# Redistribution of loads and stores over the DMA-issuing engines, and a separate completion signal for the sign product of the last layer

A Trainium2 kernel in raw Bass, reviewed for correctness before it was run.

## The reference

~~~python
import numpy as np
import jax
import jax.numpy as jnp
def _softmax(x, axis=-1):
    return jax.nn.softmax(x, axis=axis)
def _gelu(x):
    return jax.nn.gelu(x, approximate=True)
def _silu(x):
    return jax.nn.silu(x)
def _sigmoid(x):
    return jax.nn.sigmoid(x)
def _layernorm(x, axis=-1, eps=1e-05):
    m = jnp.mean(x, axis=axis, keepdims=True)
    v = jnp.var(x, axis=axis, keepdims=True)
    return (x - m) / jnp.sqrt(v + eps)
def _scatter_add(tgt, idx, src, axis=0):
    return tgt.at[idx].add(src)
def _segment_sum(src, seg, n):
    return jax.ops.segment_sum(src, seg, n)
kernel_name = 'mk_cond_resid_d4_seqx_r8_a96619'
def setup_inputs(seed: int=0):
    np.random.seed(seed)
    _w = jnp.asarray
    def _rec_inputs():
        import jax
        import jax.numpy as jnp
        _rk = jax.random.key(seed)
        x = -0.000125 + 0.9999 * jax.random.normal(jax.random.fold_in(_rk, 1), (8, 128, 512), jnp.float32)
        _lenS = 128 - jax.random.randint(jax.random.fold_in(_rk, 7), (8,), 0, max(1, 128 // 4) + 1, jnp.int32)
        _lenS2 = 128 - jax.random.randint(jax.random.fold_in(_rk, 8), (8,), 0, max(1, 128 // 4) + 1, jnp.int32)
        itok_B_6_15 = jax.random.randint(jax.random.fold_in(_rk, 11), (8,), 6, 16, jnp.int32)
        itok_B_3_7 = jax.random.randint(jax.random.fold_in(_rk, 12), (8,), 3, 8, jnp.int32)
        itok_B_1_14 = jax.random.randint(jax.random.fold_in(_rk, 13), (8,), 1, 15, jnp.int32)
        condB_coeff = 0.00219231 + 0.0100837 * jax.random.normal(jax.random.fold_in(_rk, 14), (8,), jnp.float32)
        _validS = jnp.arange(128)[None, :] < _lenS[:, None]
        _validS2 = jnp.arange(128)[None, :] < _lenS2[:, None]
        _causal = jnp.tril(jnp.ones((128, 128), dtype=bool))
        mask_Bx4096x4096_ik1 = jnp.where(jnp.ones((8, 512, 512), dtype=bool), 1, 0).astype(jnp.int32)
        return (x, itok_B_6_15, itok_B_3_7, itok_B_1_14, condB_coeff, mask_Bx4096x4096_ik1)
    x, itok_B_6_15, itok_B_3_7, itok_B_1_14, condB_coeff, mask_Bx4096x4096_ik1 = _rec_inputs()
    def _L0_cond_setup():
        import jax, jax.numpy as jnp
        import numpy as np
        B, S, D_IN, D_OUT = (4, 256, 512, 512)
        RANK, MAX_LORAS = (16, 32)
        key = jax.random.key(seed)
        ks = jax.random.split(key, 6)
        x = jax.random.normal(ks[0], (B, S, D_IN), dtype=jnp.float32)
        adapter_ids = jax.random.randint(ks[1], (B,), 0, MAX_LORAS)
        base_weight = jax.random.normal(ks[2], (D_OUT, D_IN), dtype=jnp.float32) * D_IN ** (-0.5)
        base_bias = jax.random.normal(ks[3], (D_OUT,), dtype=jnp.float32) * 0.01
        lora_A_w = jax.random.normal(ks[4], (MAX_LORAS, RANK, D_IN), dtype=jnp.float32) * D_IN ** (-0.5)
        lora_B_w = jax.random.normal(ks[5], (MAX_LORAS, D_OUT, RANK), dtype=jnp.float32) * RANK ** (-0.5)
        return {'x': x, 'adapter_ids': adapter_ids, 'base_weight': base_weight, 'base_bias': base_bias, 'lora_A_w': lora_A_w, 'lora_B_w': lora_B_w}
    _L0_cond_all = _L0_cond_setup()
    _L0_cond_in = {k: v for k, v in _L0_cond_all.items() if k in ('base_weight', 'base_bias', 'lora_A_w', 'lora_B_w')}
    del _L0_cond_all
    def _L1_cond_setup():
        import jax, jax.numpy as jnp
        import numpy as np
        MAX_LORAS, OUT, IN = (8, 512, 512)
        B, S = (4, 256)
        key = jax.random.key(seed)
        k1, k2, k3 = jax.random.split(key, 3)
        x = jax.random.normal(k1, (B, S, IN), dtype=jnp.float32)
        weight = jax.random.normal(k2, (MAX_LORAS, OUT, IN), dtype=jnp.float32) * 0.02
        adapter_ids = jax.random.randint(k3, (B,), 0, MAX_LORAS, dtype=jnp.int32)
        return {'x': x, 'weight': weight, 'adapter_ids': adapter_ids}
    _L1_cond_all = _L1_cond_setup()
    _L1_cond_in = {k: v for k, v in _L1_cond_all.items() if k in ('weight',)}
    del _L1_cond_all
    def _L2_cond_setup():
        import jax, jax.numpy as jnp
        import numpy as np
        B, S, D_IN = (8, 256, 512)
        A, D_OUT = (16, 512)
        key = jax.random.key(seed)
        k1, k2, k3 = jax.random.split(key, 3)
        x = jax.random.normal(k1, (B, S, D_IN), dtype=jnp.float32)
        weight = jax.random.normal(k2, (A, D_OUT, D_IN), dtype=jnp.float32) * 0.02
        adapter_ids = jax.random.randint(k3, (B,), 0, A, dtype=jnp.int64)
        return {'x': x, 'weight': weight, 'adapter_ids': adapter_ids}
    _L2_cond_all = _L2_cond_setup()
    _L2_cond_in = {k: v for k, v in _L2_cond_all.items() if k in ('weight',)}
    del _L2_cond_all
    def _L3_cond_setup():
        import jax, jax.numpy as jnp
        import numpy as np
        B, S, D_IN, D_OUT = (4, 64, 512, 512)
        key = jax.random.key(seed)
        k1, k2, k3, k4, k5 = jax.random.split(key, 5)
        hidden_states = jax.random.normal(k1, (B, S, D_IN), dtype=jnp.float32)
        W = jax.random.normal(k2, (D_OUT, D_IN), dtype=jnp.float32) * 0.02
        b = jax.random.normal(k3, (D_OUT,), dtype=jnp.float32) * 0.02
        coeff = jax.random.normal(k4, (B,), dtype=jnp.float32) * 0.01
        mask = jax.random.randint(k5, (B, D_IN, D_OUT), 0, 2, dtype=jnp.int32)
        return {'hidden_states': hidden_states, 'W': W, 'b': b, 'coeff': coeff, 'mask': mask}
    _L3_cond_all = _L3_cond_setup()
    _L3_cond_in = {k: v for k, v in _L3_cond_all.items() if k in ('W', 'b')}
    del _L3_cond_all
    return {'x': x, 'itok_B_6_15': itok_B_6_15, 'itok_B_3_7': itok_B_3_7, 'itok_B_1_14': itok_B_1_14, 'condB_coeff': condB_coeff, 'mask_Bx4096x4096_ik1': mask_Bx4096x4096_ik1, 'L0_cond_base_weight': _L0_cond_in['base_weight'], 'L0_cond_base_bias': _L0_cond_in['base_bias'], 'L0_cond_lora_A_w': _L0_cond_in['lora_A_w'], 'L0_cond_lora_B_w': _L0_cond_in['lora_B_w'], 'L1_cond_weight': _L1_cond_in['weight'], 'L2_cond_weight': _L2_cond_in['weight'], 'L3_cond_W': _L3_cond_in['W'], 'L3_cond_b': _L3_cond_in['b']}
def reference(x, itok_B_6_15, itok_B_3_7, itok_B_1_14, condB_coeff, mask_Bx4096x4096_ik1, L0_cond_base_weight, L0_cond_base_bias, L0_cond_lora_A_w, L0_cond_lora_B_w, L1_cond_weight, L2_cond_weight, L3_cond_W, L3_cond_b):
    import jax
    import jax.numpy as jnp
    def _L0_cond_ref(x, adapter_ids, base_weight, base_bias, lora_A_w, lora_B_w):
        import jax, jax.numpy as jnp
        import numpy as np
        B, S, D_IN, D_OUT = (4, 256, 512, 512)
        RANK, MAX_LORAS = (16, 32)
        result = jnp.einsum('bsd,od->bso', x, base_weight) + base_bias
        A = lora_A_w[adapter_ids]
        Bw = lora_B_w[adapter_ids]
        h = jnp.einsum('bsd,brd->bsr', x, A)
        lora_out = jnp.einsum('bsr,bor->bso', h, Bw)
        result = result + lora_out
        return result.astype(x.dtype)
    def _L1_cond_ref(x, weight, adapter_ids):
        import jax, jax.numpy as jnp
        import numpy as np
        MAX_LORAS, OUT, IN = (8, 512, 512)
        B, S = (4, 256)
        w = weight[adapter_ids]
        return jnp.einsum('bsi,boi->bso', x, w)
    def _L2_cond_ref(x, weight, adapter_ids):
        import jax, jax.numpy as jnp
        import numpy as np
        B, S, D_IN = (8, 256, 512)
        A, D_OUT = (16, 512)
        w = weight[adapter_ids]
        return jnp.einsum('bij,bkj->bik', x, w)
    def _L3_cond_ref(hidden_states, W, b, coeff, mask):
        import jax, jax.numpy as jnp
        import numpy as np
        B, S, D_IN, D_OUT = (4, 64, 512, 512)
        output = jnp.einsum('bsi,oi->bso', hidden_states, W) + b
        sign = (2 * mask - 1).astype(hidden_states.dtype)
        diff = jnp.einsum('bsi,bio->bso', hidden_states, sign)
        return output + diff * coeff[:, None, None]
    x = x + _L0_cond_ref(x, itok_B_6_15, L0_cond_base_weight, L0_cond_base_bias, L0_cond_lora_A_w, L0_cond_lora_B_w)
    x = x + _L1_cond_ref(x, L1_cond_weight, itok_B_3_7)
    x = x + _L2_cond_ref(x, L2_cond_weight, itok_B_1_14)
    x = x + _L3_cond_ref(x, L3_cond_W, L3_cond_b, condB_coeff, mask_Bx4096x4096_ik1)
    return x
_drawn_inputs = setup_inputs
def setup_inputs(seed=0):
    import zlib
    import numpy as np
    out = dict(_drawn_inputs(seed))
    spreads = {}
    factors = {'L0_cond_base_bias': 8.0, 'L3_cond_b': 7.066}
    for name, (base, spread) in spreads.items():
        noise = np.random.default_rng([zlib.crc32(name.encode()), seed]).standard_normal(out[name].shape)
        drawn = base * np.exp(spread * noise) if base else spread * noise
        out[name] = jnp.asarray(drawn.astype(out[name].dtype))
    for name, factor in factors.items():
        out[name] = (out[name] * factor).astype(out[name].dtype)
    return out
~~~

## The kernel before

This version passed the check below.

~~~python
from contextlib import ExitStack
import concourse.bass as bass
from concourse import mybir
ALU = mybir.AluOpType
ACT = mybir.ActivationFunctionType
F32 = mybir.dt.float32
F32R = mybir.dt.float32r
I32 = mybir.dt.int32
P = 128
Q = 32
def adapter_chain(nc, x, ids_lora, ids_w1, ids_w2, coeff, mask, base_w, base_b, lora_a, lora_b, w1, w2, w3, b3, out):
    NB, S, D = x.shape
    C = D // P
    R = lora_a.shape[1]
    KB = D // Q
    assert S == P and D == P * C and 2 * R == Q and R * C <= P
    ctx = ExitStack()
    with ctx:
        def sb(name, shape, dt=F32):
            return ctx.enter_context(nc.sbuf_tensor(name, shape, dt))
        def ps(name, shape):
            return ctx.enter_context(nc.psum_tensor(name, shape, F32))
        def sem(name):
            return ctx.enter_context(nc.semaphore(name))
        ident = sb("ident", [P, P])
        ids = sb("ids", [1, 3 * NB], I32)
        coeff_all = sb("coeff_all", [P, NB])
        bias_row = sb("bias_row", [1, 2 * D])
        bias_hi = sb("bias_hi", [1, 2 * D], F32R)
        bias_lo = sb("bias_lo", [1, 2 * D], F32R)
        ones2 = sb("ones2", [2, P], F32R)
        bias3 = sb("bias3", [2, D], F32R)
        base_raw = sb("base_raw", [P, C, D])
        w3_raw = sb("w3_raw", [P, C, D])
        base_hi = sb("base_hi", [P, C, D], F32R)
        base_lo = sb("base_lo", [P, C, D], F32R)
        w3_hi = sb("w3_hi", [P, C, D], F32R)
        w3_lo = sb("w3_lo", [P, C, D], F32R)
        w1_raw = sb("w1_raw", [P, KB, P])
        w2_raw = sb("w2_raw", [P, KB, P])
        w1_t = sb("w1_t", [P, C, D])
        w2_t = sb("w2_t", [P, C, D])
        w1_hi = sb("w1_hi", [P, C, D], F32R)
        w1_lo = sb("w1_lo", [P, C, D], F32R)
        w2_hi = sb("w2_hi", [P, C, D], F32R)
        w2_lo = sb("w2_lo", [P, C, D], F32R)
        mask_raw = sb("mask_raw", [P, C * D], I32)
        sign = sb("sign", [P, C, D], F32R)
        a_raw = sb("a_raw", [R, D])
        lora_at = sb("lora_at", [P, C, 3, 2 * R], F32R)
        b_raw = sb("b_raw", [3 * Q, KB, R])
        b_t = sb("b_t", [3 * Q, D])
        h_stack = sb("h_stack", [P, S], F32R)
        b_stack = sb("b_stack", [P, D], F32R)
        x_n = [sb(f"x{l}_n", [P, D]) for l in range(4)]
        x_hi = [sb(f"x{l}_hi", [P, C, S], F32R) for l in range(4)]
        x_lo = [sb(f"x{l}_lo", [P, C, S], F32R) for l in range(4)]
        diff = sb("diff", [P, D])
        y_n = sb("y_n", [P, D])
        ps_31 = ps("ps_31", [P, D])
        ps_sign = ps("ps_sign", [P, D])
        ps_20 = ps("ps_20", [P, D])
        ps_xt = [ps(f"ps_xt{k}", [P, C, S]) for k in range(2)]
        ps_lora = ps("ps_lora", [P, 512])
        ps_wt = [ps(f"ps_wt{k}", [P, C, P]) for k in range(2)]
        ps_h = ps_lora[0:3 * 2 * R, 0:S]
        ps_at = ps_lora[:, S:S + C * R].rearrange("p (c r) -> p c r", c=C)
        ids_ld = sem("ids_ld")
        small_ld = sem("small_ld")
        bias_put = sem("bias_put")
        base_ld = [sem(f"base_ld{k}") for k in range(C)]
        w3_ld = sem("w3_ld")
        x_ld = sem("x_ld")
        a_ld = sem("a_ld")
        b_ld = sem("b_ld")
        w1_ld = sem("w1_ld")
        w2_ld = sem("w2_ld")
        mask_ld = sem("mask_ld")
        y_st = sem("y_st")
        ident_zero = sem("ident_zero")
        ident_ok = sem("ident_ok")
        ones_ok = sem("ones_ok")
        bias_hi_ok = sem("bias_hi_ok")
        bias_lo_ok = sem("bias_lo_ok")
        diag_ok = sem("diag_ok")
        shared_tp = sem("shared_tp")
        shared_hi = sem("shared_hi")
        shared_lo = sem("shared_lo")
        x_tp = [sem(f"x{l}_tp") for l in range(4)]
        x_hi_ok = [sem(f"x{l}_hi_ok") for l in range(4)]
        x_lo_ok = [sem(f"x{l}_lo_ok") for l in range(4)]
        x_ok = [None] + [sem(f"x{l}_ok") for l in range(1, 4)]
        mm = [sem(f"mm{l}") for l in range(4)]
        a_tp = sem("a_tp")
        a_hi_ok = sem("a_hi_ok")
        a_lo_ok = sem("a_lo_ok")
        h_mm = sem("h_mm")
        h_hi_ok = sem("h_hi_ok")
        h_lo_ok = sem("h_lo_ok")
        b_tp = sem("b_tp")
        b_hi_ok = sem("b_hi_ok")
        b_lo_ok = sem("b_lo_ok")
        w1_tp = sem("w1_tp")
        w2_tp = sem("w2_tp")
        w1_hi_ok = sem("w1_hi_ok")
        w2_hi_ok = sem("w2_hi_ok")
        w1_lo_ok = sem("w1_lo_ok")
        w2_lo_ok = sem("w2_lo_ok")
        sign_ok = sem("sign_ok")
        diff_ok = sem("diff_ok")
        y_ok = sem("y_ok")
        LAST = NB + 3
        LOOP = (4, NB)
        def run_steps(eng, step):
            for t in range(LOOP[0]):
                step(t, [0 <= t - l < NB for l in range(4)])
            with eng.Fori(*LOOP) as t:
                step(t, [True] * 4)
            for t in range(LOOP[1], LAST):
                step(t, [0 <= t - l < NB for l in range(4)])
        def after(eng, s, n):
            if not isinstance(n, int) or n > 0:
                eng.wait_ge(s, n)
        halves = [(h * C // 2, (h + 1) * C // 2) for h in range(2)]
        block = ctx.enter_context(nc.Block())
        @block.sync
        def _(sp):
            def load_shared(dst, src, k, s):
                sp.dma_start(dst[:, k, :], src[k * P:(k + 1) * P, :]).then_inc(s, 16)
            sp.dma_start(x_n[0][:], x[0]).then_inc(x_ld, 16)
            for k in range(C):
                load_shared(base_raw, base_w, k, base_ld[k])
            for k, v in enumerate((ids_lora, ids_w1, ids_w2)):
                sp.dma_start(ids[:, k * NB:(k + 1) * NB], v.rearrange("(a b) -> a b", a=1)).then_inc(ids_ld, 16)
            for k, v in enumerate((base_b, b3)):
                sp.dma_start(bias_row[:, k * D:(k + 1) * D], v.rearrange("(a b) -> a b", a=1)).then_inc(small_ld, 16)
            sp.dma_start(coeff_all[:], coeff.rearrange("(a b) -> a b", a=1).broadcast_to([P, NB])).then_inc(small_ld, 16)
            sp.wait_ge(ids_ld, 3 * 16)
            def load_adapter(dst, weights, k, t, s):
                i = sp.value_load(ids[0:1, bass.ds(t + k * NB, 1)], min_val=0, max_val=weights.shape[0] - 1)
                for q in range(P // Q):
                    src = weights[bass.ds(i, 1), :, q * P:(q + 1) * P]
                    sp.dma_start(dst[q * Q:(q + 1) * Q], src.rearrange("a (k r) i -> (a r) k i", r=Q)).then_inc(s, 16)
            def step(t, on):
                if on[0]:
                    if not isinstance(t, int) or t > 0:
                        after(sp, x_tp[0], t)
                        sp.dma_start(x_n[0][:], x[bass.ds(t, 1)].rearrange("a s d -> (a s) d")).then_inc(x_ld, 16)
                    i = sp.value_load(ids[0:1, bass.ds(t, 1)], min_val=0, max_val=lora_a.shape[0] - 1)
                    after(sp, a_tp, t)
                    sp.dma_start(a_raw[:], lora_a[bass.ds(i, 1)].rearrange("a r d -> (a r) d")).then_inc(a_ld, 16)
                    after(sp, b_tp, t)
                    for q in range(3):
                        sp.dma_start(b_raw[q * Q:(q + 1) * Q],
                                     lora_b[bass.ds(i, 1)].rearrange("a (p k) r -> (a p) k r", k=KB)).then_inc(b_ld, 16)
                    after(sp, w1_tp, t * C)
                    load_adapter(w1_raw, w1, 1, t, w1_ld)
                    after(sp, w2_tp, t * C)
                    load_adapter(w2_raw, w2, 2, t, w2_ld)
                    if isinstance(t, int) and t == 0:
                        sp.wait_ge(bias_lo_ok, 1)
                        for dst, src in ((b_stack[3 * Q:3 * Q + 1], bias_hi[:, 0:D]), (b_stack[3 * Q + 1:3 * Q + 2], bias_lo[:, 0:D]),
                                         (bias3[0:1], bias_hi[:, D:2 * D]), (bias3[1:2], bias_lo[:, D:2 * D])):
                            sp.dma_start(dst.bitcast(F32), src.bitcast(F32)).then_inc(bias_put, 16)
                        for k in range(C):
                            load_shared(w3_raw, w3, k, w3_ld)
                if on[1]:
                    after(sp, sign_ok, t - 1)
                    sp.dma_start(mask_raw[:], mask[bass.ds(t - 1, 1)].rearrange("a (p c) o -> (a p) (c o)", c=C)).then_inc(mask_ld, 16)
            run_steps(sp, step)
        @block.gpsimd
        def _(pool):
            nc.gpsimd.memset(ident[:], 0.0).then_inc(ident_zero, 1)
            pool.wait_ge(ident_zero, 1)
            nc.gpsimd.affine_select(out=ident[:], in_=ident[:], compare_op=ALU.not_equal, fill=1.0, base=0,
                                    pattern=[[-1, P]], channel_multiplier=1).then_inc(ident_ok, 1)
            pool.wait_ge(ident_ok, 1)
            nc.gpsimd.memset(ones2[:].bitcast(F32), 1.0).then_inc(ones_ok, 1)
            pool.wait_ge(ones_ok, 1)
            nc.gpsimd.memset(h_stack[3 * Q:P].bitcast(F32), 1.0).then_inc(ones_ok, 1)
            pool.wait_ge(ones_ok, 2)
            def step(t, on):
                if on[3]:
                    pool.wait_ge(y_ok, t - 2)
                    pool.dma_start(out[bass.ds(t - 3, 1)].rearrange("a s d -> (a s) d"), y_n[:]).then_inc(y_st, 16)
                if on[0]:
                    for h, (a, b) in enumerate(halves):
                        pool.wait_ge(w1_hi_ok, 2 * t + h + 1)
                        nc.gpsimd.tensor_tensor(w1_lo[:, a:b], w1_t[:, a:b], w1_hi[:, a:b].bitcast(F32),
                                                ALU.subtract).then_inc(w1_lo_ok, 1)
            run_steps(pool, step)
            pool.wait_ge(y_st, 16 * NB)
        @block.scalar
        def _(act):
            act.wait_ge(small_ld, 3 * 16)
            nc.scalar.activation(bias_hi[:], bias_row[:], ACT.Copy).then_inc(bias_hi_ok, 1)
            def shared_round(dst, n):
                for k in range(C):
                    act.wait_ge(shared_tp, n + k + 1)
                    nc.scalar.activation(dst[:, :, k * P:(k + 1) * P], ps_wt[k % 2][:], ACT.Copy).then_inc(shared_hi, 1)
            def x_round(l, b):
                act.wait_ge(x_tp[l], b + 1)
                after(act, mm[l], b)
                nc.scalar.activation(x_hi[l][:], ps_xt[1 - l % 2][:], ACT.Copy).then_inc(x_hi_ok[l], 1)
            def w_round(dst, src, b, tp, used, ok):
                for h, (a, e) in enumerate(halves):
                    act.wait_ge(tp, C * b + e)
                    if h == 0:
                        after(act, used, b)
                    nc.scalar.activation(dst[:, a:e], src[:, a:e], ACT.Copy).then_inc(ok, 1)
            shared_round(base_hi, 0)
            def step(t, on):
                if on[1]:
                    x_round(1, t - 1)
                if on[3]:
                    act.wait_ge(mm[3], t - 2)
                    after(act, y_ok, t - 3)
                    nc.scalar.activation(diff[:], ps_sign[:], ACT.Copy,
                                         scale=coeff_all[:, bass.ds(t - 3, 1)]).then_inc(diff_ok, 1)
                if on[2]:
                    act.wait_ge(mask_ld, 16 * (t - 1))
                    after(act, mm[3], t - 2)
                    nc.scalar.activation(sign[:].rearrange("p c o -> p (c o)"), mask_raw[:], ACT.Copy,
                                         scale=2.0, bias=-1.0).then_inc(sign_ok, 1)
                if on[0]:
                    x_round(0, t)
                    act.wait_ge(a_tp, t + 1)
                    after(act, h_mm, t)
                    nc.scalar.activation(lora_at[:, :, :, 0:R], ps_at.unsqueeze(2).broadcast_to([P, C, 3, R]),
                                         ACT.Copy).then_inc(a_hi_ok, 1)
                if on[1]:
                    w_round(w2_hi, w2_t, t - 1, w2_tp, mm[2], w2_hi_ok)
                if on[2]:
                    x_round(3, t - 2)
                if on[0]:
                    act.wait_ge(b_tp, t + 1)
                    after(act, mm[0], t)
                    nc.scalar.activation(b_stack[0:3 * Q], b_t[:], ACT.Copy).then_inc(b_hi_ok, 1)
                    act.wait_ge(h_mm, t + 1)
                    nc.scalar.activation(h_stack[0:3 * Q], ps_h, ACT.Copy).then_inc(h_hi_ok, 1)
                    w_round(w1_hi, w1_t, t, w1_tp, mm[1], w1_hi_ok)
                    act.wait_ge(mm[0], t + 1)
                    after(act, x_ok[2], t)
                    nc.scalar.activation(x_n[1][:], ps_20[:], ACT.Copy).then_inc(x_ok[1], 1)
                if on[1]:
                    x_round(2, t - 1)
                if isinstance(t, int) and t == 1:
                    shared_round(w3_hi, C)
            run_steps(act, step)
        @block.vector
        def _(dve):
            def shared_diag(raw, k, n):
                v = raw[:, k, k * P:(k + 1) * P]
                nc.vector.tensor_tensor(v, v, ident[:], ALU.add).then_inc(diag_ok, 1)
            def shared_rest(lo, hi, n):
                for k in range(C):
                    dve.wait_ge(shared_hi, n + k + 1)
                    nc.vector.tensor_tensor(lo[:, :, k * P:(k + 1) * P], ps_wt[k % 2][:],
                                            hi[:, :, k * P:(k + 1) * P].bitcast(F32), ALU.subtract).then_inc(shared_lo, 1)
            def x_rest(l, b):
                dve.wait_ge(x_hi_ok[l], b + 1)
                nc.vector.tensor_tensor(x_lo[l][:], ps_xt[1 - l % 2][:], x_hi[l][:].bitcast(F32),
                                        ALU.subtract).then_inc(x_lo_ok[l], 1)
            def w_turn(dst, raw, b, ld, used, tp):
                dve.wait_ge(ld, 16 * (P // Q) * (b + 1))
                after(dve, used, 2 * b)
                for c in range(C):
                    nc.vector.transpose(dst[:, c, :].rearrange("p (k j) -> p k j", j=Q),
                                        raw[:].rearrange("p k (j c) -> p c k j", c=C)[:, c]).then_inc(tp, 1)
            dve.wait_ge(ident_ok, 1)
            for k in range(C):
                dve.wait_ge(base_ld[k], 16)
                shared_diag(base_raw, k, 0)
            dve.wait_ge(bias_hi_ok, 1)
            nc.vector.tensor_tensor(bias_lo[:], bias_row[:], bias_hi[:].bitcast(F32), ALU.subtract).then_inc(bias_lo_ok, 1)
            shared_rest(base_lo, base_hi, 0)
            def step(t, on):
                if on[1]:
                    w_turn(w2_t, w2_raw, t - 1, w2_ld, w2_lo_ok, w2_tp)
                    x_rest(1, t - 1)
                if on[0]:
                    dve.wait_ge(b_ld, 3 * 16 * (t + 1))
                    after(dve, b_lo_ok, t)
                    nc.vector.transpose(b_t[:].rearrange("q (p k) -> q k p", k=KB),
                                        b_raw[:].unsqueeze(2).broadcast_to([3 * Q, KB, 2, R])).then_inc(b_tp, 1)
                if on[3]:
                    dve.wait_ge(diff_ok, t - 2)
                    after(dve, y_st, 16 * (t - 3))
                    nc.vector.tensor_tensor(y_n[:], ps_31[:], diff[:], ALU.add).then_inc(y_ok, 1)
                if on[2]:
                    dve.wait_ge(mm[2], t - 1)
                    nc.vector.tensor_tensor(x_n[3][:], ps_20[:], x_n[2][:], ALU.add).then_inc(x_ok[3], 1)
                if on[0]:
                    x_rest(0, t)
                    dve.wait_ge(a_hi_ok, t + 1)
                    nc.vector.tensor_tensor(lora_at[:, :, :, R:2 * R], ps_at.unsqueeze(2).broadcast_to([P, C, 3, R]),
                                            lora_at[:, :, :, 0:R].bitcast(F32), ALU.subtract).then_inc(a_lo_ok, 1)
                    w_turn(w1_t, w1_raw, t, w1_ld, w1_lo_ok, w1_tp)
                if on[1]:
                    if on[2]:
                        dve.wait_ge(x_ok[3], t - 1)
                    dve.wait_ge(mm[1], t)
                    nc.vector.tensor_tensor(x_n[2][:], ps_31[:], x_n[1][:], ALU.add).then_inc(x_ok[2], 1)
                if on[2]:
                    x_rest(3, t - 2)
                if on[0]:
                    dve.wait_ge(b_hi_ok, t + 1)
                    nc.vector.tensor_tensor(b_stack[2 * Q:3 * Q], b_t[2 * Q:3 * Q], b_stack[2 * Q:3 * Q].bitcast(F32),
                                            ALU.subtract).then_inc(b_lo_ok, 1)
                    dve.wait_ge(h_hi_ok, t + 1)
                    nc.vector.tensor_tensor(h_stack[Q:2 * Q], ps_h[Q:2 * Q], h_stack[Q:2 * Q].bitcast(F32),
                                            ALU.subtract).then_inc(h_lo_ok, 1)
                if on[1]:
                    for h, (a, e) in enumerate(halves):
                        dve.wait_ge(w2_hi_ok, 2 * (t - 1) + h + 1)
                        nc.vector.tensor_tensor(w2_lo[:, a:e], w2_t[:, a:e], w2_hi[:, a:e].bitcast(F32),
                                                ALU.subtract).then_inc(w2_lo_ok, 1)
                    x_rest(2, t - 1)
                if isinstance(t, int) and t == 1:
                    dve.wait_ge(w3_ld, 16 * C)
                    for k in range(C):
                        shared_diag(w3_raw, k, C)
                    shared_rest(w3_lo, w3_hi, C)
            run_steps(dve, step)
        @block.tensor
        def _(pe):
            def shared_turn(raw, n):
                for k in range(C):
                    pe.wait_ge(diag_ok, n + k + 1)
                    after(pe, shared_lo, n + k - 1)
                    for c in range(C):
                        last = nc.tensor.transpose(ps_wt[k % 2][:, c, :], raw[:, k, c:D:C], ident[:])
                    last.then_inc(shared_tp, 1)
            def x_turn(l):
                for c in range(C):
                    last = nc.tensor.transpose(ps_xt[1 - l % 2][:, c, :], x_n[l][:, c:D:C], ident[:])
                last.then_inc(x_tp[l], 1)
            def products(dst, l, hi, lo, closes=True):
                for c in range(C):
                    nc.tensor.matmul(dst, x_hi[l][:, c], hi[:, c], start=(c == 0), stop=False)
                    nc.tensor.matmul(dst, x_hi[l][:, c], lo[:, c], start=False, stop=False)
                    last = nc.tensor.matmul(dst, x_lo[l][:, c], hi[:, c], start=False, stop=(closes and c == C - 1))
                return last
            pe.wait_ge(ident_ok, 1)
            shared_turn(base_raw, 0)
            def step(t, on):
                if on[3]:
                    pe.wait_ge(x_lo_ok[3], t - 2)
                    if isinstance(t, int) and t == 3:
                        pe.wait_ge(shared_lo, 2 * C)
                    products(ps_31[:], 3, w3_hi, w3_lo, closes=False)
                    nc.tensor.matmul(ps_31[:], ones2[:], bias3[:], start=False, stop=True)
                    pe.wait_ge(sign_ok, t - 2)
                    after(pe, diff_ok, t - 3)
                    for c in range(C):
                        nc.tensor.matmul(ps_sign[:], x_hi[3][:, c], sign[:, c], start=(c == 0), stop=False)
                        last = nc.tensor.matmul(ps_sign[:], x_lo[3][:, c], sign[:, c], start=False, stop=(c == C - 1))
                    last.then_inc(mm[3], 1)
                if on[1]:
                    pe.wait_ge(x_ok[1], t)
                    x_turn(1)
                if on[2]:
                    pe.wait_ge(x_lo_ok[2], t - 1)
                    pe.wait_ge(w2_lo_ok, 2 * (t - 1))
                    products(ps_20[:], 2, w2_hi, w2_lo).then_inc(mm[2], 1)
                if on[0]:
                    pe.wait_ge(a_ld, 16 * (t + 1))
                    pe.wait_ge(x_ld, 16 * (t + 1))
                    x_turn(0)
                    for c in range(C):
                        last = nc.tensor.transpose(ps_at[:, c, :], a_raw[:, c:D:C], ident[0:R, 0:R])
                    last.then_inc(a_tp, 1)
                if on[1]:
                    pe.wait_ge(x_lo_ok[1], t)
                    pe.wait_ge(w1_lo_ok, 2 * t)
                    if on[3]:
                        pe.wait_ge(y_ok, t - 2)
                    products(ps_31[:], 1, w1_hi, w1_lo).then_inc(mm[1], 1)
                if on[2]:
                    pe.wait_ge(x_ok[3], t - 1)
                    x_turn(3)
                if on[0]:
                    pe.wait_ge(x_lo_ok[0], t + 1)
                    pe.wait_ge(a_lo_ok, t + 1)
                    for c in range(C):
                        a = lora_at[:, c].rearrange("p n r -> p (n r)")
                        nc.tensor.matmul(ps_h, a, x_hi[0][:, c], start=(c == 0), stop=False)
                        last = nc.tensor.matmul(ps_h, a, x_lo[0][:, c], start=False, stop=(c == C - 1))
                    last.then_inc(h_mm, 1)
                    if isinstance(t, int) and t == 0:
                        pe.wait_ge(shared_lo, C)
                        pe.wait_ge(ones_ok, 2)
                        pe.wait_ge(bias_put, 4 * 16)
                    products(ps_20[:], 0, base_hi, base_lo, closes=False)
                    pe.wait_ge(h_lo_ok, t + 1)
                    pe.wait_ge(b_lo_ok, t + 1)
                    nc.tensor.matmul(ps_20[:], h_stack[0:3 * Q + 2], b_stack[0:3 * Q + 2],
                                     start=False, stop=True).then_inc(mm[0], 1)
                if on[1]:
                    pe.wait_ge(x_ok[2], t)
                    x_turn(2)
                if isinstance(t, int) and t == 1:
                    shared_turn(w3_raw, C)
            run_steps(pe, step)
_INS = ['x', 'itok_B_6_15', 'itok_B_3_7', 'itok_B_1_14', 'condB_coeff', 'mask_Bx4096x4096_ik1',
        'L0_cond_base_weight', 'L0_cond_base_bias', 'L0_cond_lora_A_w', 'L0_cond_lora_B_w',
        'L1_cond_weight', 'L2_cond_weight', 'L3_cond_W', 'L3_cond_b']
def kernel(**inputs):
    import numpy as _np
    import concourse.bacc as _bacc
    from concourse import mybir as _mybir
    from concourse.bass_utils import run_bass_kernel_spmd as _run
    nc = _bacc.Bacc("TRN2", target_bir_lowering=False, num_devices=1)
    arrays, args = {}, []
    for name in _INS:
        a = _np.ascontiguousarray(inputs[name])
        arrays[f"in_{name}_dram"] = a
        args.append(nc.dram_tensor(f"in_{name}_dram", a.shape, _mybir.dt.from_np(a.dtype), kind="ExternalInput").ap())
    shape = inputs['x'].shape
    args.append(nc.dram_tensor("out_0_dram", shape, _mybir.dt.from_np(_np.dtype('float32')), kind="ExternalOutput").ap())
    adapter_chain(nc, *args)
    r = _run(nc, [arrays], core_ids=[0])
    return r.results[0]["out_0_dram"]
~~~

## The change

The version shortens the start-up path by keeping the sync queue for the large transfers. The scalar queue loads the adapter ids, the gpsimd queue handles the small bias and coefficient transfers, and the bias split moves behind the base-weight rounding. The third weight matrix becomes one DMA, and the output store moves to the sync queue. In layer 3 the sign product now runs before the weight product and signals its own semaphore `mm_sign`, so that the scaled difference can start earlier.

~~~diff
--- before.py
+++ after.py
@@ -90,8 +90,9 @@
         x_hi_ok = [sem(f"x{l}_hi_ok") for l in range(4)]
         x_lo_ok = [sem(f"x{l}_lo_ok") for l in range(4)]
         x_ok = [None] + [sem(f"x{l}_ok") for l in range(1, 4)]
         mm = [sem(f"mm{l}") for l in range(4)]
+        mm_sign = sem("mm_sign")
         a_tp = sem("a_tp")
         a_hi_ok = sem("a_hi_ok")
         a_lo_ok = sem("a_lo_ok")
         h_mm = sem("h_mm")
@@ -124,29 +125,20 @@
         halves = [(h * C // 2, (h + 1) * C // 2) for h in range(2)]
         block = ctx.enter_context(nc.Block())
         @block.sync
         def _(sp):
-            def load_shared(dst, src, k, s):
-                sp.dma_start(dst[:, k, :], src[k * P:(k + 1) * P, :]).then_inc(s, 16)
-            sp.dma_start(x_n[0][:], x[0]).then_inc(x_ld, 16)
             for k in range(C):
-                load_shared(base_raw, base_w, k, base_ld[k])
-            for k, v in enumerate((ids_lora, ids_w1, ids_w2)):
-                sp.dma_start(ids[:, k * NB:(k + 1) * NB], v.rearrange("(a b) -> a b", a=1)).then_inc(ids_ld, 16)
-            for k, v in enumerate((base_b, b3)):
-                sp.dma_start(bias_row[:, k * D:(k + 1) * D], v.rearrange("(a b) -> a b", a=1)).then_inc(small_ld, 16)
-            sp.dma_start(coeff_all[:], coeff.rearrange("(a b) -> a b", a=1).broadcast_to([P, NB])).then_inc(small_ld, 16)
+                sp.dma_start(base_raw[:, k, :], base_w[k * P:(k + 1) * P, :]).then_inc(base_ld[k], 16)
             sp.wait_ge(ids_ld, 3 * 16)
             def load_adapter(dst, weights, k, t, s):
                 i = sp.value_load(ids[0:1, bass.ds(t + k * NB, 1)], min_val=0, max_val=weights.shape[0] - 1)
                 for q in range(P // Q):
                     src = weights[bass.ds(i, 1), :, q * P:(q + 1) * P]
                     sp.dma_start(dst[q * Q:(q + 1) * Q], src.rearrange("a (k r) i -> (a r) k i", r=Q)).then_inc(s, 16)
             def step(t, on):
                 if on[0]:
-                    if not isinstance(t, int) or t > 0:
-                        after(sp, x_tp[0], t)
-                        sp.dma_start(x_n[0][:], x[bass.ds(t, 1)].rearrange("a s d -> (a s) d")).then_inc(x_ld, 16)
+                    after(sp, x_tp[0], t)
+                    sp.dma_start(x_n[0][:], x[bass.ds(t, 1)].rearrange("a s d -> (a s) d")).then_inc(x_ld, 16)
                     i = sp.value_load(ids[0:1, bass.ds(t, 1)], min_val=0, max_val=lora_a.shape[0] - 1)
                     after(sp, a_tp, t)
                     sp.dma_start(a_raw[:], lora_a[bass.ds(i, 1)].rearrange("a r d -> (a r) d")).then_inc(a_ld, 16)
                     after(sp, b_tp, t)
@@ -157,18 +149,17 @@
                     load_adapter(w1_raw, w1, 1, t, w1_ld)
                     after(sp, w2_tp, t * C)
                     load_adapter(w2_raw, w2, 2, t, w2_ld)
                     if isinstance(t, int) and t == 0:
-                        sp.wait_ge(bias_lo_ok, 1)
-                        for dst, src in ((b_stack[3 * Q:3 * Q + 1], bias_hi[:, 0:D]), (b_stack[3 * Q + 1:3 * Q + 2], bias_lo[:, 0:D]),
-                                         (bias3[0:1], bias_hi[:, D:2 * D]), (bias3[1:2], bias_lo[:, D:2 * D])):
-                            sp.dma_start(dst.bitcast(F32), src.bitcast(F32)).then_inc(bias_put, 16)
-                        for k in range(C):
-                            load_shared(w3_raw, w3, k, w3_ld)
+                        sp.dma_start(w3_raw[:], w3.rearrange("(k p) i -> p k i", p=P)).then_inc(w3_ld, 16)
+                if on[3]:
+                    sp.wait_ge(y_ok, t - 2)
+                    sp.dma_start(out[bass.ds(t - 3, 1)].rearrange("a s d -> (a s) d"), y_n[:]).then_inc(y_st, 16)
                 if on[1]:
                     after(sp, sign_ok, t - 1)
                     sp.dma_start(mask_raw[:], mask[bass.ds(t - 1, 1)].rearrange("a (p c) o -> (a p) (c o)", c=C)).then_inc(mask_ld, 16)
             run_steps(sp, step)
+            sp.wait_ge(y_st, 16 * NB)
         @block.gpsimd
         def _(pool):
             nc.gpsimd.memset(ident[:], 0.0).then_inc(ident_zero, 1)
             pool.wait_ge(ident_zero, 1)
@@ -178,23 +169,26 @@
             nc.gpsimd.memset(ones2[:].bitcast(F32), 1.0).then_inc(ones_ok, 1)
             pool.wait_ge(ones_ok, 1)
             nc.gpsimd.memset(h_stack[3 * Q:P].bitcast(F32), 1.0).then_inc(ones_ok, 1)
             pool.wait_ge(ones_ok, 2)
+            for k, v in enumerate((base_b, b3)):
+                pool.dma_start(bias_row[:, k * D:(k + 1) * D], v.rearrange("(a b) -> a b", a=1)).then_inc(small_ld, 16)
+            pool.dma_start(coeff_all[:], coeff.rearrange("(a b) -> a b", a=1).broadcast_to([P, NB])).then_inc(small_ld, 16)
+            pool.wait_ge(bias_lo_ok, 1)
+            for dst, src in ((b_stack[3 * Q:3 * Q + 1], bias_hi[:, 0:D]), (b_stack[3 * Q + 1:3 * Q + 2], bias_lo[:, 0:D]),
+                             (bias3[0:1], bias_hi[:, D:2 * D]), (bias3[1:2], bias_lo[:, D:2 * D])):
+                pool.dma_start(dst.bitcast(F32), src.bitcast(F32)).then_inc(bias_put, 16)
             def step(t, on):
-                if on[3]:
-                    pool.wait_ge(y_ok, t - 2)
-                    pool.dma_start(out[bass.ds(t - 3, 1)].rearrange("a s d -> (a s) d"), y_n[:]).then_inc(y_st, 16)
                 if on[0]:
                     for h, (a, b) in enumerate(halves):
                         pool.wait_ge(w1_hi_ok, 2 * t + h + 1)
                         nc.gpsimd.tensor_tensor(w1_lo[:, a:b], w1_t[:, a:b], w1_hi[:, a:b].bitcast(F32),
                                                 ALU.subtract).then_inc(w1_lo_ok, 1)
             run_steps(pool, step)
-            pool.wait_ge(y_st, 16 * NB)
         @block.scalar
         def _(act):
-            act.wait_ge(small_ld, 3 * 16)
-            nc.scalar.activation(bias_hi[:], bias_row[:], ACT.Copy).then_inc(bias_hi_ok, 1)
+            for k, v in enumerate((ids_lora, ids_w1, ids_w2)):
+                act.dma_start(ids[:, k * NB:(k + 1) * NB], v.rearrange("(a b) -> a b", a=1)).then_inc(ids_ld, 16)
             def shared_round(dst, n):
                 for k in range(C):
                     act.wait_ge(shared_tp, n + k + 1)
                     nc.scalar.activation(dst[:, :, k * P:(k + 1) * P], ps_wt[k % 2][:], ACT.Copy).then_inc(shared_hi, 1)
@@ -208,19 +202,21 @@
                     if h == 0:
                         after(act, used, b)
                     nc.scalar.activation(dst[:, a:e], src[:, a:e], ACT.Copy).then_inc(ok, 1)
             shared_round(base_hi, 0)
+            act.wait_ge(small_ld, 3 * 16)
+            nc.scalar.activation(bias_hi[:], bias_row[:], ACT.Copy).then_inc(bias_hi_ok, 1)
             def step(t, on):
                 if on[1]:
                     x_round(1, t - 1)
                 if on[3]:
-                    act.wait_ge(mm[3], t - 2)
+                    act.wait_ge(mm_sign, t - 2)
                     after(act, y_ok, t - 3)
                     nc.scalar.activation(diff[:], ps_sign[:], ACT.Copy,
                                          scale=coeff_all[:, bass.ds(t - 3, 1)]).then_inc(diff_ok, 1)
                 if on[2]:
                     act.wait_ge(mask_ld, 16 * (t - 1))
-                    after(act, mm[3], t - 2)
+                    after(act, mm_sign, t - 2)
                     nc.scalar.activation(sign[:].rearrange("p c o -> p (c o)"), mask_raw[:], ACT.Copy,
                                          scale=2.0, bias=-1.0).then_inc(sign_ok, 1)
                 if on[0]:
                     x_round(0, t)
@@ -270,11 +266,11 @@
             dve.wait_ge(ident_ok, 1)
             for k in range(C):
                 dve.wait_ge(base_ld[k], 16)
                 shared_diag(base_raw, k, 0)
+            shared_rest(base_lo, base_hi, 0)
             dve.wait_ge(bias_hi_ok, 1)
             nc.vector.tensor_tensor(bias_lo[:], bias_row[:], bias_hi[:].bitcast(F32), ALU.subtract).then_inc(bias_lo_ok, 1)
-            shared_rest(base_lo, base_hi, 0)
             def step(t, on):
                 if on[1]:
                     w_turn(w2_t, w2_raw, t - 1, w2_ld, w2_lo_ok, w2_tp)
                     x_rest(1, t - 1)
@@ -284,8 +280,9 @@
                     nc.vector.transpose(b_t[:].rearrange("q (p k) -> q k p", k=KB),
                                         b_raw[:].unsqueeze(2).broadcast_to([3 * Q, KB, 2, R])).then_inc(b_tp, 1)
                 if on[3]:
                     dve.wait_ge(diff_ok, t - 2)
+                    dve.wait_ge(mm[3], t - 2)
                     after(dve, y_st, 16 * (t - 3))
                     nc.vector.tensor_tensor(y_n[:], ps_31[:], diff[:], ALU.add).then_inc(y_ok, 1)
                 if on[2]:
                     dve.wait_ge(mm[2], t - 1)
@@ -316,9 +313,9 @@
                         nc.vector.tensor_tensor(w2_lo[:, a:e], w2_t[:, a:e], w2_hi[:, a:e].bitcast(F32),
                                                 ALU.subtract).then_inc(w2_lo_ok, 1)
                     x_rest(2, t - 1)
                 if isinstance(t, int) and t == 1:
-                    dve.wait_ge(w3_ld, 16 * C)
+                    dve.wait_ge(w3_ld, 16)
                     for k in range(C):
                         shared_diag(w3_raw, k, C)
                     shared_rest(w3_lo, w3_hi, C)
             run_steps(dve, step)
@@ -345,18 +342,18 @@
             shared_turn(base_raw, 0)
             def step(t, on):
                 if on[3]:
                     pe.wait_ge(x_lo_ok[3], t - 2)
-                    if isinstance(t, int) and t == 3:
-                        pe.wait_ge(shared_lo, 2 * C)
-                    products(ps_31[:], 3, w3_hi, w3_lo, closes=False)
-                    nc.tensor.matmul(ps_31[:], ones2[:], bias3[:], start=False, stop=True)
                     pe.wait_ge(sign_ok, t - 2)
                     after(pe, diff_ok, t - 3)
                     for c in range(C):
                         nc.tensor.matmul(ps_sign[:], x_hi[3][:, c], sign[:, c], start=(c == 0), stop=False)
                         last = nc.tensor.matmul(ps_sign[:], x_lo[3][:, c], sign[:, c], start=False, stop=(c == C - 1))
-                    last.then_inc(mm[3], 1)
+                    last.then_inc(mm_sign, 1)
+                    if isinstance(t, int) and t == 3:
+                        pe.wait_ge(shared_lo, 2 * C)
+                    products(ps_31[:], 3, w3_hi, w3_lo, closes=False)
+                    nc.tensor.matmul(ps_31[:], ones2[:], bias3[:], start=False, stop=True).then_inc(mm[3], 1)
                 if on[1]:
                     pe.wait_ge(x_ok[1], t)
                     x_turn(1)
                 if on[2]:
~~~

## The check

The check is the build for the chip, then a run in the instruction-level simulator with its race detector on. The run must end, and the outputs must be finite and agree with the reference within bounds. The ways it can end:

A. it passes
B. a data race: two accesses to the same memory (SBUF, PSUM or DRAM) that nothing orders, a PSUM bank conflict among them
C. a semaphore race: a wait that different increments can meet, or an increment or clear that is not ordered with a wait and can change what the wait sees
D. deadlock or hang: instructions wait on each other for ever, whether the build finds the cycle, the simulator stops, or the run times out
E. NaN or inf turns up in an output or on the way
F. wrong values: finite, but they differ from the reference by more than the check allows
G. a read of memory that was never written or still holds another tile's data, or an access out of bounds
H. the build refuses the kernel: no space, an operand or instruction that the hardware rules do not allow, or a check of the builder such as low-precision accumulation
I. the chip stops the program with an error

## The review, before the run

Here NB = 8 and C = 4. Every engine runs steps 0–3, a loop over 4–7, then steps 8–10. Layer l handles batch t − l.

**Split of `mm[3]`.** At step t the PE finishes the sign product of batch t−3, which brings `mm_sign` to t−2. It then finishes the weight and bias product, which brings `mm[3]` to t−2.
- ACT reads `ps_sign` after `act.wait_ge(mm_sign, t - 2)`. The next write of that bank, in step t+1, waits for `diff_ok` t−2.
- ACT overwrites `sign` with batch t−2 after `mm_sign` t−2, so batch t−3's matmuls are done.
- `diff_ok` no longer implies that `ps_31` is complete, and DVE gained `dve.wait_ge(mm[3], t - 2)` before it reads `ps_31`.
- `x_round(3, t-2)` still waits for `mm[3]` t−2. That increment now sits on the later bias matmul, so it covers all readers of `x_hi[3]` and `x_lo[3]`.

**Reuse of `ps_31`.** The layer-3 write at step t follows `x_lo_ok[3]` t−2. DVE raises that in step t−1, after its `y_n` instruction of that step. This also covers steps 9 and 10, where the `y_ok` wait under `on[1]` is absent. The layer-1 result was read before `x_ok[2]`, for which PE waits at the end of each step up to 8. The layer-1 write of step t still waits for `y_ok` t−2. The sign group is closed before the weight group opens, and the two use different banks.

**Store on the sync queue (least trusted place).** SP now blocks on `sp.wait_ge(y_ok, t - 2)` in the middle of a step, so a cycle would have to pass through a load issued later.
- DVE reaches its `y_n` of step t after w2 of batch t−1 (loaded in SP step t−1) and `b_ld` of batch t (issued earlier in SP step t).
- It also needs `diff_ok` and `mm[3]`. These need the sign of batch t−3, whose mask SP loaded in step t−2, and `x_tp[1]` t, which PE raises without any load of SP step t.
- The earlier SP wait `w2_tp` ≥ 4t is met by DVE's first work in step t.
- The mask held back behind the store (batch t−1) is first needed in ACT step t+1.
- At t = 3 the chain adds `shared_lo` ≥ 8, from the end of DVE step 1, whose w3 load SP issued in step 0.

No cycle appears. DVE waits for `y_st` ≥ 16(t−3) before rewriting `y_n`, so one store is in flight at a time. The final `sp.wait_ge(y_st, 16 * NB)` expects 128 from eight stores.

**Start-up.**
- ACT issues three id loads before any wait, and SP waits for 48 before `value_load`.
- Pool issues three loads on `small_ld`, and ACT waits for 48.
- The base round needs only `ident_ok`, `base_ld`, `diag_ok`, `shared_tp`, `shared_hi` and `shared_lo`, none of which depends on the bias.
- Then come `bias_hi`, `bias_lo` and Pool's four DMAs on `bias_put` (64). PE waits for 64 in step 0.
- Pool holds back `w1_lo` until then, but nothing before `bias_lo_ok` needs `w1_lo`.
- Pool's `bias_lo_ok` wait also covers `bias_hi`, because DVE waited for `bias_hi_ok`.
- Rows 96 and 97 of `b_stack` do not overlap the ACT and DVE writes to rows 0–95.

**Other counts and layouts.**
- `w3.rearrange("(k p) i -> p k i", p=P)` gives the layout of the four former loads. One DMA gives 16, which matches `dve.wait_ge(w3_ld, 16)`.
- `x[0]` is now loaded in step 0, so `x_ld` still reaches 16(t+1).
- No semaphore mixes issuing engines, and multi-DMA semaphores are waited on at their full totals.

**Pool without the store.** The reuse of `w1_lo` never depended on the store. ACT's `mm[1]` wait precedes `w1_hi_ok`, for which Pool waits.

**Build and numerics.** The transfers moved to Pool and ACT are plain copies; the float32r ones are bitcast on both sides, so no cast arises. The Trainium skill's DMA page allows HWDGE issue from SP and ACT, and these are the two used. PSUM still takes eight banks. The arithmetic is the same per accumulator.

Chances: A 93%, B 2%, C 1%, D 2%, E 0.3%, F 0.5%, G 0.4%, H 0.7%, I 0.1%.

Forecast: A.

## The result

The version passed the check.

## Which parts matter

Each of these was run through the same check:

- the change without its part at lines 182 to 196 (from `def step(t, on):`) of the kernel before: deadlocked ("DeadlockException: Deadlock detected! / simulate(): machine quiescent with 43 timeline(s) still parked — deadlock: /   core 0 I-1107: parked on DeviceAcquire { device: Engine { engine: PE, component: WAIT_STAGE }, role: OTHER, parts: DeviceParts { mask: 65535, mode: 0 } }")

## Why

**The split of `mm[3]`.** Before the change, one increment after the sign matmuls told every reader, DVE through `diff_ok`, that both layer-3 results were ready. Now the PE closes the sign group first with `last.then_inc(mm_sign, 1)`. The weight and bias group then ends in `.then_inc(mm[3], 1)`. Each reader waits for the signal of what it touches:
- ACT reads `ps_sign` and rewrites `sign` after `mm_sign` t−2. The later weight product uses neither.
- DVE reads `ps_31`, and `diff_ok` on its own no longer proves that bank finished. In steps 3 to 8 ACT's earlier `x_round(1, t - 1)` still orders it, because it waits for a PE transpose issued after the weight product; steps 9 and 10 have no such wait. The added `dve.wait_ge(mm[3], t - 2)` does. Without it, `y_n` at steps 9 and 10 could read a bank the PE is still writing (not run).
- `x_round(3, t - 2)` keeps `after(act, mm[l], b)`, so it waits for the later increment. Its wait on `x_tp[3]` orders it too, because the PE issues `x_turn(3)` after that step's weight product.

**Reuse of `ps_31`.** The layer-3 write at step t follows `pe.wait_ge(x_lo_ok[3], t - 2)`. DVE raises that count in step t−1, later in code than that step's `y_n`. This also covers steps 9 and 10, where the `y_ok` wait under `on[1]` is off.

**The store on the sync queue.** In SP's step, `sp.wait_ge(y_ok, t - 2)` stands after the whole `on[0]` block. In DVE's step t, `dve.wait_ge(b_ld, 3 * 16 * (t + 1))` stands before `y_n`. SP has therefore issued the `b_raw` loads of batch t before it waits for the `y_n` that follows them. A store placed ahead of `on[0]` would close a cycle: SP waits for `y_ok`, while DVE, earlier in its own step, waits for loads that SP has not issued (not run). The mask behind the store, batch t−1, is first needed in ACT's step t+1.

**Start-up.** SP issues only the base loads before it waits for the ids. ACT issues three id loads before any wait of its own, and 3 × 16 meets `sp.wait_ge(ids_ld, 3 * 16)`. Pool issues three loads on `small_ld`, which meets ACT's 48. Pool waits for `bias_lo_ok` before its steps. DVE raises it after `shared_rest(base_lo, base_hi, 0)`, which needs nothing from Pool but `ident`, already written. The single `w3` DMA gives 16, and DVE's wait fell from 64 to 16 with it. The old wait would never have been met (not run).

**The run with a part left out.** The part from `def step(t, on):` holds Pool's new bias and coefficient loads, the removal of Pool's store, and ACT's id loads in place of its opening bias work. Without it, the rest of the change still deletes SP's id and small loads, so nobody issues them. ACT stops at its first line, `act.wait_ge(small_ld, 3 * 16)`. SP stops at `ids_ld`. These are waits without a producer, not a ring.

The rest queue up behind them. DVE needs `shared_hi` from ACT. In `shared_turn`, the PE at k = 2 needs `shared_lo` ≥ 1 from DVE. The PE instruction in the message fits this chain of followers, but the message does not name the root; that comes from the code.

**Not settled.** That run shows the loads must gain an issuer when they lose one. It does not test the place of the store, the new `mm[3]` wait or the other slips above. No run shows a time, so any gain in speed is unproven.

## On a chip

The pass shows ordering and values in the simulator, but not whether the moved transfers make the kernel faster on a chip. The Trainium skill's DMA page says that all issuing engines share the same 16 DMA engines and that spreading the issue saves only sequencer time, so the benefit needs a measurement there.

## The review in hindsight

The forecast was right. Two steps decided it. The first was the remark that "`diff_ok` no longer implies that `ps_31` is complete", paired at once with the added wait on `mm[3]`; by the code, the steps that need that wait are 9 and 10. The second was the walk through the store on the sync queue, which listed what `y_n` needs and found each load issued earlier by SP, including "`b_ld` of batch t (issued earlier in SP step t)".

The start-up counts (48 on `ids_ld`, 48 on `small_ld`, 64 on `bias_put`, 16 on `w3_ld`) were matched to their issuers. The run with a part left out shows that this check was needed, since loads without an issuer hang the kernel. No step of the review is contradicted by the runs.

## What to carry to other kernels

When loads move from one engine's queue to another, check for every semaphore that the increments still exist and still add up to the wait; the run with the new issuers left out deadlocked. When one completion signal is split in two, list every wait on the old signal and every wait that relied on it through another semaphore, as DVE did through `diff_ok`, and check that each is still ordered after the accesses it depends on. When a blocking store joins a queue that also issues loads, check that every load needed before the awaited result stands earlier in that queue.
